# A change to a kernel

A Trainium2 kernel in Tile for eight cores. Each change is traced through the code before it is run; then its result is given, and at the end why.

## The inputs

From the reference program:

~~~python
kernel_name = 'mk_conv_preact_d2_conv_nhwc96_bfefe8'
~~~

The reference program's inputs, by name, type and shape, before any split over the cores:

~~~text
x: bfloat16 [8, 64, 64, 96]
L0_conv_in_proj_w: bfloat16 [384, 96]
L0_conv_conv_w: bfloat16 [192, 1, 3, 3]
L0_conv_conv_b: bfloat16 [192]
L0_conv_x_proj_w: bfloat16 [4, 38, 192]
L0_conv_dt_proj_w: bfloat16 [4, 192, 6]
L0_conv_dt_proj_b: bfloat16 [4, 192]
L0_conv_A_logs: bfloat16 [768, 16]
L0_conv_Ds: bfloat16 [768]
L0_conv_ln_g: bfloat16 [192]
L0_conv_ln_b: bfloat16 [192]
L0_conv_out_proj_w: bfloat16 [96, 192]
L1_conv_W1: bfloat16 [384, 96]
L1_conv_b1: bfloat16 [384]
L1_conv_W2: bfloat16 [96, 384]
L1_conv_b2: bfloat16 [96]
L1_conv_coef: bfloat16 [384, 3]
~~~

## The kernel

This version passes the check below.

~~~python
import numpy as np
import ml_dtypes
import concourse.bass as bass
from concourse import mybir
from concourse.libnrt import PhysicalAddress, get_dma_mask_from_physical, logical_to_physical_core_id
BF = mybir.dt.bfloat16
F32 = mybir.dt.float32
A = mybir.AluOpType
AF = mybir.ActivationFunctionType
PSUM = bass.MemoryType.PSUM
def input_shard_spec():
    return {"x": (("core_a", "core_b", "hbm"), None, None, None)}
def _resample():
    n = 128
    r = np.ones(n)
    r[33:96] = 0.0
    up = np.zeros((n, 64))
    for j in range(64):
        z = np.zeros(n)
        z[2 * j] = 1.0
        up[:, j] = np.fft.ifft(np.fft.fft(z) * 2 * r).real
    r[32] = 0.5
    r[96] = 0.5
    dn = np.zeros((64, n))
    for j in range(n):
        z = np.zeros(n)
        z[j] = 1.0
        dn[:, j] = np.fft.ifft(np.fft.fft(z) * r).real[::2]
    return up, dn
def _consts():
    up, dn = _resample()
    c = np.zeros((128, 840), np.float32)
    c[:, 0:128] = np.eye(128)
    c[0:64, 128:256] = up.T
    c[64:128, 128:256] = up.T
    c[:, 256:320] = dn.T
    m = -np.ones((128, 192), np.float32)
    m[np.arange(128), np.arange(128)] += 192
    c[:, 320:512] = m
    c[:, 512:576] = m[:, 128:192]
    m = -np.ones((128, 192), np.float32)
    m[np.arange(64), 128 + np.arange(64)] += 192
    m[64 + np.arange(64), 128 + np.arange(64)] += 192
    c[:, 576:768] = m
    c[:, 768:832] = m[:, 128:192]
    c[np.arange(128), 832 + np.arange(128) // 64 * 4 + np.arange(128) % 4] = 1.0
    g = np.zeros((96, 96), np.float32)
    for i in range(96):
        for j in range(96):
            if i // 3 == j // 3:
                g[i, j] = 1.0 / 3.0
    return c.astype(ml_dtypes.bfloat16), g
def kernel(tc, ins, outs):
    nc = tc.nc
    V, S, G, T = nc.vector, nc.scalar, nc.gpsimd, nc.tensor
    cnp, gnp = _consts()
    cd = nc.inline_tensor(cnp, name="kconst")
    gd = nc.inline_tensor(gnp, name="kgroup")
    x = ins["x"]
    out = outs[0]
    bc_d = [[nc.dram_tensor("bc_scratch%d%d" % (k, h), (2, 38, 1024), BF) for h in range(2)] for k in range(4)]
    dg_d = [nc.dram_tensor("diag_scratch%d" % i, (16, 128, 1024), BF) for i in range(2)]
    cb_d = nc.dram_tensor("cb_scratch", (4, 2048), BF)
    HL = 2048
    def small(pool, src, shape, name, rearr=None, f32=True, eng=None):
        t = pool.tile(shape, BF, name=name + "_b")
        (eng or nc.sync).dma_start(out=t[:], in_=src)
        if not f32:
            return t
        t2 = pool.tile(shape, F32, name=name)
        G.tensor_copy(t2[:], t[:])
        return t2
    with tc.tile_pool(name="res", bufs=1) as res:
        wcm = tc.tile_pool(name="w", bufs=1)
        wp = wcm.__enter__()
        xv = x.rearrange("b h w c -> (b h w) c")
        pcm = tc.tile_pool(name="pro", bufs=1)
        pp = pcm.__enter__()
        K = res.tile([128, 840], BF, name="K")
        x_sb = pp.tile([128, 32, 96], BF, name="x_sb")
        xpix = xv.rearrange("(p j) c -> p j c", p=128)
        win = pp.tile([128, 3, 96], BF, name="win")
        wr = pp.tile([128, 96], BF, name="wr")
        wi = ins["L0_conv_in_proj_w"]
        cw_m = wp.tile([128, 9], BF, name="cw_m")
        cw_r = wp.tile([128, 9], BF, name="cw_r")
        cwv = ins["L0_conv_conv_w"].rearrange("d a h w -> d (a h w)")
        nc.sync.dma_start(out=x_sb[:, 0:16, :], in_=xpix[:, 0:16, :])
        nc.scalar.dma_start(out=K[:, 0:128], in_=cd[:, 0:128])
        nc.scalar.dma_start(out=x_sb[:, 16:32, :], in_=xpix[:, 16:32, :])
        nc.sync.dma_start(out=win[:], in_=wi.rearrange("(j p) c -> p j c", p=128))
        nc.scalar.dma_start(out=cw_m[:], in_=cwv[0:128])
        nc.sync.dma_start(out=wr[0:64], in_=wi[128:192])
        nc.scalar.dma_start(out=cw_r[0:64], in_=cwv[128:192])
        nc.sync.dma_start(out=wr[64:128], in_=wi[128:192])
        nc.scalar.dma_start(out=cw_r[64:128], in_=cwv[128:192])
        ident = K[:, 0:128]
        UT = K[:, 128:256]
        DT = K[:, 256:320]
        Cm = K[:, 320:576]
        Cr = K[:, 576:832]
        G96 = res.tile([96, 96], F32, name="G96")
        nc.sync.dma_start(out=G96[:], in_=gd[:, :])
        nc.gpsimd.dma_start(out=K[:, 128:840], in_=cd[:, 128:840])
        sel8 = K[:, 832:840]
        ones = res.tile([128, 128], BF, name="ones")
        V.memset(ones[:], 1.0)
        sz_m = res.tile([128, 4096], BF, name="sz_m")
        sz_r = res.tile([128, 4096], BF, name="sz_r")
        Ym = res.tile([128, 4096], BF, name="Ym")
        Uw = res.tile([128, 4096], BF, name="Uw")
        Yr = Uw
        WG = res.tile([128, 4, 96], BF, name="WG")
        G.memset(WG[:], 0.0)
        W1T = res.tile([96, 384], BF, name="W1T")
        W2T = res.tile([128, 3, 96], BF, name="W2T")
        W1n = res.tile([128, 3, 96], BF, name="W1n")
        cb = wp.tile([128, 2], BF, name="cb_b")
        ln = wp.tile([128, 4], BF, name="ln_b")
        dtb_b = wp.tile([128, 6], BF, name="dtb_b")
        Dt_b = wp.tile([128, 6], BF, name="Dt_b")
        Al_b = wp.tile([128, 6, 16], BF, name="Al_b")
        cbv = ins["L0_conv_conv_b"].rearrange("(d o) -> d o", o=1)
        gv = ins["L0_conv_ln_g"].rearrange("(d o) -> d o", o=1)
        bv = ins["L0_conv_ln_b"].rearrange("(d o) -> d o", o=1)
        dbv = ins["L0_conv_dt_proj_b"].rearrange("k d -> d k")
        Dv = ins["L0_conv_Ds"].rearrange("(k d) -> d k", k=4)
        Av = ins["L0_conv_A_logs"].rearrange("(k d) n -> d k n", k=4)
        dwv = ins["L0_conv_dt_proj_w"].rearrange("k d r -> d k r")
        xp = pp.tile([38, 4, 192], BF, name="xp")
        dw = pp.tile([128, 6, 12], BF, name="dw")
        wo = pp.tile([96, 192], BF, name="wo")
        w2 = pp.tile([96, 384], BF, name="w2")
        V.memset(ln[:], 0.0)
        V.memset(dw[:], 0.0)
        sy, sc, gp = nc.sync, nc.scalar, nc.gpsimd
        sc.dma_start(out=cb[:, 0:1], in_=cbv[0:128])
        sy.dma_start(out=cb[0:64, 1:2], in_=cbv[128:192])
        sy.dma_start(out=cb[64:128, 1:2], in_=cbv[128:192])
        sy.dma_start(out=xp[:], in_=ins["L0_conv_x_proj_w"].rearrange("k c d -> c k d"))
        for o in range(2):
            sy.dma_start(out=Al_b[64 * o:64 * o + 64, 4:6, :], in_=Av[128:192, o:4:2, :])
        gp.dma_start(out=Al_b[:, 0:4, :], in_=Av[0:128])
        gp.dma_start(out=dw[:, 0:4, 0:6], in_=dwv[0:128])
        for o in range(2):
            sy.dma_start(out=dw[64 * o:64 * o + 64, 4:6, 6 * o:6 * o + 6], in_=dwv[128:192, o:4:2, :])
        with nc.allow_non_contiguous_dma(reason="tiny vectors"):
            for (dst, v) in ((dtb_b, dbv), (Dt_b, Dv)):
                gp.dma_start(out=dst[:, 0:4], in_=v[0:128])
                for o in range(2):
                    sy.dma_start(out=dst[64 * o:64 * o + 64, 4:6], in_=v[128:192, o:4:2])
        gp.dma_start(out=wo[:], in_=ins["L0_conv_out_proj_w"][:, :])
        gp.dma_start(out=W1n[:], in_=ins["L1_conv_W1"].rearrange("(j p) c -> p j c", p=128))
        gp.dma_start(out=w2[:], in_=ins["L1_conv_W2"][:, :])
        sy.dma_start(out=ln[:, 0:1], in_=gv[0:128])
        sy.dma_start(out=ln[0:64, 1:2], in_=gv[128:192])
        sy.dma_start(out=ln[:, 2:3], in_=bv[0:128])
        sy.dma_start(out=ln[0:64, 3:4], in_=bv[128:192])
        cbf = wp.tile([128, 2], F32, name="cbf")
        V.tensor_copy(cbf[:], cb[:])
        lnf = res.tile([128, 4], F32, name="lnf")
        V.tensor_copy(lnf[:], ln[:])
        dtb = wp.tile([128, 6], F32, name="dtb")
        V.tensor_copy(dtb[:], dtb_b[:])
        Dtf = wp.tile([128, 6], F32, name="Dtf")
        V.tensor_copy(Dtf[:], Dt_b[:])
        An = wp.tile([128, 96], F32, name="An")
        S.activation(An[:], Al_b[:].rearrange("p t n -> p (t n)"), AF.Exp)
        V.tensor_scalar(An[:], An[:], -1.0, None, A.mult)
        cwf_m = wp.tile([128, 9], F32, name="cwf_m")
        V.tensor_copy(cwf_m[:], cw_m[:])
        cwf_r = wp.tile([128, 9], F32, name="cwf_r")
        V.tensor_copy(cwf_r[:], cw_r[:])
        DD = wp.tile([128, 6, 128], BF, name="DD")
        for t in range(6):
            V.tensor_scalar(DD[:, t, :], ident, Dtf[:, t:t + 1], None, A.mult)
        Un = wp.tile([128, 4096], BF, name="Un")
        Yx = Un
        Ux = wp.tile([128, 4096], BF, name="Ux")
        XPT_m = wp.tile([128, 4, 38], BF, name="XPT_m")
        XPT_r = wp.tile([128, 4, 38], BF, name="XPT_r")
        G.memset(XPT_r[:], 0.0)
        G.memset(Ux[64:128], 0.0)
        dtT = wp.tile([12, 6, 128], BF, name="dtT")
        with tc.tile_pool(name="psP", bufs=8, space=PSUM) as psP:
            def pst(shape, dt=F32):
                return psP.tile(shape, dt, tag="p", name="pst")
            xT = pp.tile([96, 4096], BF, name="xT")
            xn = pp.tile([96, 66, 66], BF, name="xn")
            G.memset(xn[:], 0.0)
            st = pp.tile([96, 8, 6], F32, name="st")
            zt = pp.tile([128, 1024], BF, name="zt")
            G.memset(zt[:], 0.0)
            for i in range(2):
                nc.sync.dma_start(out=dg_d[i][:, :, :].rearrange("n p f -> p n f"), in_=zt[:].unsqueeze(1).broadcast_to([128, 16, 1024]))
            for g in range(4):
                pt = pst([96, 8, 128], BF)
                for j in range(8):
                    T.transpose(pt[:, j, :], x_sb[:, g * 8 + j, :], ident)
                S.copy(xT[:].rearrange("c (p j) -> c j p", j=32)[:, g * 8:g * 8 + 8, :], pt[:])
                for m in range(2):
                    V.bn_stats(st[:, 2 * g + m, :], pt[:, 4 * m:4 * m + 4, :].rearrange("c j p -> c (j p)"))
            mv = pp.tile([96, 2], F32, name="mv")
            V.bn_aggr(mv[:], st[:].rearrange("p a b -> p (a b)"))
            eps5 = wp.tile([128, 1], F32, name="eps5")
            V.memset(eps5[:], 1e-5)
            def group_stats(mv, pool, psget, nm):
                e2 = pool.tile([96, 2], F32, name=nm + "e2")
                V.tensor_copy(e2[:, 0:1], mv[:, 0:1])
                V.tensor_tensor(e2[:, 1:2], mv[:, 0:1], mv[:, 0:1], A.mult)
                V.tensor_tensor(e2[:, 1:2], e2[:, 1:2], mv[:, 1:2], A.add)
                pg = psget([96, 2])
                T.matmul(pg[:], lhsT=G96[:], rhs=e2[:], start=True, stop=True)
                gm = pool.tile([96, 4], F32, name=nm + "gm")
                V.tensor_copy(gm[:, 0:2], pg[:])
                V.tensor_tensor(gm[:, 2:3], gm[:, 0:1], gm[:, 0:1], A.mult)
                V.tensor_tensor(gm[:, 1:2], gm[:, 1:2], gm[:, 2:3], A.subtract)
                V.tensor_scalar(gm[:, 1:2], gm[:, 1:2], 1e-5, None, A.add)
                S.activation(gm[:, 3:4], gm[:, 1:2], AF.Sqrt)
                rs = pool.tile([96, 1], F32, name=nm + "rs")
                V.reciprocal(rs[:], gm[:, 3:4])
                return gm, rs
            gm, rs1 = group_stats(mv, pp, lambda s: pst(s), "g1")
            V.tensor_scalar(xn[:, 1:65, 1:65], xT[:].rearrange("p (h w) -> p h w", h=64), gm[:, 0:1], rs1[:, 0:1], A.subtract, A.mult)
            wt_nm = pp.tile([128, 9, 96], BF, name="wt_nm")
            wt_nr = pp.tile([128, 9, 96], BF, name="wt_nr")
            for t in range(9):
                V.tensor_scalar(wt_nm[:, t, :], win[:, 0, :], cwf_m[:, t:t + 1], None, A.mult)
                V.tensor_scalar(wt_nr[:, t, :], wr[:], cwf_r[:, t:t + 1], None, A.mult)
            wT_m = pp.tile([96, 9, 128], BF, name="wT_m")
            wT_r = pp.tile([96, 9, 128], BF, name="wT_r")
            for src, dst in ((wt_nm, wT_m), (wt_nr, wT_r)):
                for lo, hi in ((0, 8), (8, 9)):
                    pt = pst([96, 1024], BF)
                    for t in range(lo, hi):
                        T.transpose(pt[:, (t - lo) * 128:(t - lo + 1) * 128], src[:, t, :], ident)
                    S.copy(dst[:, lo:hi, :].rearrange("p a b -> p (a b)"), pt[:, 0:(hi - lo) * 128])
            wzT = pp.tile([96, 256], BF, name="wzT")
            pt = pst([96, 256], BF)
            T.transpose(pt[:, 0:128], win[:, 1, :], ident)
            T.transpose(pt[:, 128:256], win[:, 2, :], ident)
            V.tensor_copy(wzT[:, 0:192], pt[:, 64:256])
            V.tensor_copy(wzT[:, 192:256], pt[:, 192:256])
            pt = pst([128, 8, 38], BF)
            for i, k in enumerate((0, 2, 1, 3)):
                T.transpose(pt[:, i, :], xp[:, k, 0:128], ident[0:38, 0:38])
                T.transpose(pt[0:64, 4 + i, :], xp[:, k, 128:192], ident[0:38, 0:38])
            V.tensor_copy(XPT_m[:], pt[:, 0:4, :])
            V.tensor_copy(XPT_r[0:64], pt[0:64, 4:8, :])
            pt = pst([12, 6, 128], BF)
            for k in range(6):
                T.transpose(pt[:, k, :], dw[:, k, :], ident)
            V.tensor_copy(dtT[:], pt[:])
            pt = pst([128, 2, 96], BF)
            T.transpose(pt[:, 0, :], wo[:, 0:128], ident[0:96, 0:96])
            T.transpose(pt[0:64, 1, :], wo[:, 128:192], ident[0:96, 0:96])
            for m in range(2):
                V.tensor_scalar(WG[:, 2 * m, :], pt[:, 0, :], lnf[:, 2 * m:2 * m + 1], None, A.mult)
                V.tensor_scalar(WG[0:64, 2 * m + 1, :], pt[0:64, 1, :], lnf[0:64, 2 * m + 1:2 * m + 2], None, A.mult)
            pt = pst([96, 384], BF)
            for j in range(3):
                T.transpose(pt[:, j * 128:(j + 1) * 128], W1n[:, j, :], ident)
            V.tensor_copy(W1T[:], pt[:])
            pt = pst([128, 3, 96], BF)
            for j in range(3):
                T.transpose(pt[:, j, :], w2[:, j * 128:(j + 1) * 128], ident[0:96, 0:96])
            V.tensor_copy(W2T[:], pt[:])
            def nat8(ap, i):
                return ap.rearrange("p (t h w) -> p h w t", t=2, w=32)[:, 8 * i:8 * i + 8]
            def scatter(q, g):
                if q["mixed"]:
                    return
                base = dg_d[q["i"] % 2][g]
                dst = bass.AP(tensor=base.tensor, offset=base.offset, ap=[[1025, 128], [128, 8]])
                src = bc_d[q["k"]][q["c"]][1 - q["f"], 6 + g:7 + g, :].rearrange("o (b r) -> (o r) b", r=128)
                with nc.allow_non_contiguous_dma(reason="diagonals"):
                    nc.sync.dma_start(out=dst, in_=src)
            xd = pp.tile([76, 2, 4096], BF, name="xd")
            for i in range(8):
                sl = slice(i * 512, (i + 1) * 512)
                for m, wt in enumerate((wT_m, wT_r)):
                    pc = pst([128, 512])
                    for t in range(9):
                        dy, dx = t // 3, t % 3
                        T.matmul(pc[:], lhsT=wt[:, t, :], rhs=xn[:, 8 * i + dy:8 * i + dy + 8, dx:dx + 64], start=(t == 0), stop=(t == 8))
                    if m == 0:
                        S.activation(nat8(Un[:], i), pc[:].rearrange("p (h w t) -> p h w t", w=32, t=2), AF.Silu, bias=cbf[:, 0:1])
                    else:
                        S.activation(nat8(Ux[0:64], i), pc[0:64, :].rearrange("p (h w t) -> p h w t", w=32, t=2), AF.Silu, bias=cbf[0:64, 1:2])
                        ov = Ux[64:128, :].rearrange("p (t w h) -> p h t w", t=2, h=32)[:, 4 * i:4 * i + 4]
                        S.activation(ov, pc[64:128, :].rearrange("p (h t w) -> p h t w", t=2, w=64), AF.Silu, bias=cbf[64:128, 1:2])
                for m in range(2):
                    pc = pst([128, 512])
                    T.matmul(pc[:], lhsT=wzT[:, m * 128:m * 128 + 128], rhs=xn[:, 8 * i + 1:8 * i + 9, 1:65], start=True, stop=True)
                    S.activation((sz_m if m == 0 else sz_r)[:, sl], pc[:], AF.Silu)
                for m in range(2):
                    G.tensor_copy(Uw[:].rearrange("p (a w u h) -> p u h a w", a=2, w=32, u=2)[:, m, 4 * i:4 * i + 4],
                                  Un[:].rearrange("p (u h a w) -> p u h a w", u=2, a=2, w=32)[:, m, 4 * i:4 * i + 4])
                for m in range(2):
                    pc = pst([76, 512])
                    for (W_, U_, pn, fl) in ((XPT_m, Un, 128, True), (XPT_r, Ux, 128, False)):
                        rhs = U_[0:pn, :].rearrange("p (t i) -> p t i", t=2)[:, :, 256 * i:256 * i + 256] if m == 0 else nat8(U_[0:pn, :], i)
                        T.matmul(pc[:], lhsT=W_[0:pn, 2 * m:2 * m + 2, :].rearrange("p a b -> p (a b)"), rhs=rhs, start=fl, stop=not fl)
                    if m == 0:
                        V.tensor_copy(xd[:, 0, :].rearrange("p (t i) -> p t i", t=2)[:, :, 256 * i:256 * i + 256], pc[:].rearrange("p (t i) -> p t i", t=2))
                    else:
                        V.tensor_copy(xd[:, 1, :].rearrange("p (t w h) -> p h t w", t=2, h=32)[:, 4 * i:4 * i + 4], pc[:].rearrange("p (h t w) -> p h t w", t=2, w=64))
                def put(eng, k, h):
                    hs = slice(h * 1024, h * 1024 + 1024)
                    eng.dma_start(out=bc_d[k][h][:, :, :].rearrange("t r i -> r t i"), in_=xd[38 * (k // 2):38 * (k // 2) + 38, k % 2, :].rearrange("p (t i) -> p t i", t=2)[:, :, hs])
                if i == 3:
                    put(nc.sync, 0, 0)
                    put(nc.sync, 2, 0)
                    for n in range(16):
                        scatter(dict(i=0, k=0, c=0, f=0, mixed=False), n)
            put(nc.sync, 0, 1)
            put(nc.sync, 2, 1)
            for k in (1, 3):
                for h in range(2):
                    put(nc.sync, k, h)
        pcm.__exit__(None, None, None)
        HW2 = HL // 2
        def ym_w(t, w0, nw):
            return Ym[:].rearrange("p (u h t w) -> p t w u h", u=2, t=2, w=32)[:, t, w0 // 2:(w0 + nw) // 2]
        chunks = []
        for (t, k) in [(0, 0), (2, 2), (1, 1), (3, 3), (4, 0), (5, 2)]:
            back = k >= 2
            for ci, c in enumerate((1, 0) if back else (0, 1)):
                chunks.append(dict(i=len(chunks), t=t, k=k, back=back, c=c, ci=ci, mixed=t >= 4, U=Ux if t >= 4 else (Un if k % 2 == 0 else Uw)))
        zc = wp.tile([128, 2], BF, name="zc")
        V.memset(zc[:], 0.0)
        with tc.tile_pool(name="lp", bufs=2) as lp, tc.tile_pool(name="l3", bufs=3) as l3, \
                tc.tile_pool(name="l1", bufs=1) as l1, tc.tile_pool(name="l2", bufs=2) as l2, tc.tile_pool(name="l4", bufs=4) as l4, \
                tc.tile_pool(name="psA", bufs=2, space=PSUM) as psA, tc.tile_pool(name="psY", bufs=1, space=PSUM) as psY:
            def prep_load(q):
                t, k, c = q["t"], q["k"], q["c"]
                q["cs"] = cs = slice(c * HW2, (c + 1) * HW2)
                nj = 2 if q["mixed"] else 1
                w = 128 // nj
                q["dts"] = d_ = l1.tile([128, 2, HW2], BF, tag="dts", name="dts")
                for j in range(nj):
                    nc.sync.dma_start(out=d_[6 * j:6 * j + 6], in_=bc_d[k + j][c][:, 0:6, :].rearrange("t r i -> r t i"))
                if q["ci"] == 0:
                    q["hst"] = lp.tile([128, 16], BF, tag="hst", name="hst")
            def cb_load(q):
                k, cs = q["k"], q["cs"]
                nj = 2 if q["mixed"] else 1
                w = 128 // nj
                q["cbd"] = cbd = l1.tile([128, HW2], BF, tag="cbd", name="cbd")
                for j in range(nj):
                    nc.sync.dma_start(out=cbd[w * j:w * j + w, :], in_=cb_d[k + j:k + j + 1, cs].broadcast_to([w, HW2]))
            def cb_mul(q):
                V.tensor_tensor(q["cbd"][:], q["cbd"][:], q["du"][:, q["f"], :], A.mult)
            def prep(q, p):
                t, cs = q["t"], q["cs"]
                kk = 12 if q["mixed"] else 6
                if "dl" not in q:
                    q["dl"] = lp.tile([128, 2, HW2], F32, tag="dl", name="dl")
                    q["du"] = lp.tile([128, 2, HW2], BF, tag="du", name="du")
                    q["Uv"] = q["U"][:].rearrange("p (t i) -> p t i", t=2)[:, :, cs]
                pd = psA.tile([128, HW2], F32, tag="S", name="pd")
                for i in range(2):
                    sl = slice(i * 512, (i + 1) * 512)
                    T.matmul(pd[:, sl], lhsT=dtT[0:kk, t, :], rhs=q["dts"][0:kk, p, sl], start=True, stop=True)
                S.activation(q["dl"][:, p, :], pd[:], AF.Softplus, bias=dtb[:, t:t + 1])
                S.copy(q["du"][:, p, :], q["dl"][:, p, :])
            def prep2(q):
                q["d2"] = lp.tile([128, HW2], F32, tag="d2", name="d2")
                V.tensor_tensor(q["du"][:], q["du"][:], q["Uv"], A.mult)
                (G if q["mixed"] else V).tensor_tensor(q["d2"][:], q["dl"][:, 0, :], q["dl"][:, 1, :], A.add)
            def transpose_du(q):
                if q["mixed"]:
                    return
                q["duT"] = lp.tile([128, 8, 128], BF, tag="duT", name="duT")
                pt = psA.tile([128, HW2], F32, tag="S", name="pt")
                for m in range(8):
                    T.matmul(pt[:, m * 128:(m + 1) * 128], lhsT=q["du"][:, 1 - q["f"], m * 128:(m + 1) * 128], rhs=ident, start=True, stop=True)
                S.copy(q["duT"][:], pt[:].rearrange("p (a b) -> p a b", a=8))
            def bcast(dst, q, r, par):
                nj = 2 if q["mixed"] else 1
                w = 128 // nj
                for j in range(nj):
                    nc.sync.dma_start(out=dst[w * j:w * j + w], in_=bc_d[q["k"] + j][q["c"]][par, r:r + 2, :].rearrange("(o r) i -> o r i", o=1).broadcast_to([w, 2, HW2]))
            def two(name, pool=l2):
                return pool.tile([128, 2, HW2], BF, tag=name, name=name)
            def ldB(pr):
                pr["B"] = two("Bb")
                bcast(pr["B"], pr["q"], 6 + pr["n"], pr["q"]["f"])
            def ldD(pr, mixed):
                q, n = pr["q"], pr["n"]
                if q["mixed"] != mixed:
                    return
                pr["D"] = two("D")
                if mixed:
                    bcast(pr["D"], q, 6 + n, 1 - q["f"])
                else:
                    nc.sync.dma_start(out=pr["D"][:], in_=dg_d[q["i"] % 2][n:n + 2].rearrange("n p f -> p n f"))
            def ldCf(pr):
                pr["Cf"] = two("Cf")
                bcast(pr["Cf"], pr["q"], 22 + pr["n"], pr["q"]["f"])
            def ldCs(pr):
                pr["Cs"] = two("Cs")
                bcast(pr["Cs"], pr["q"], 22 + pr["n"], 1 - pr["q"]["f"])
            def asc(st):
                i = st["q"]["t"] * 16 + st["n"]
                return An[:, i:i + 1]
            def expa(st):
                pr = st["pr"]
                if st["m"] == 0:
                    pr["a"] = l2.tile([128, 2, 2, HW2], BF, tag="a", name="a")
                S.activation(pr["a"][:, st["m"]], st["q"]["dl"][:], AF.Exp, scale=asc(st))
            def expa2(st):
                st["a2"] = l3.tile([128, HW2], F32, tag="a2", name="a2")
                S.activation(st["a2"][:], st["q"]["d2"][:], AF.Exp, scale=asc(st))
            def rows2(ap):
                return ap.unsqueeze(1).broadcast_to([128, 2, HW2])
            def mulb(pr):
                q = pr["q"]
                pr["b"] = two("b")
                V.tensor_tensor(pr["b"][:], rows2(q["du"][:, q["f"], :]), pr["B"][:], A.mult)
                if q["mixed"]:
                    pr["bs"] = two("bs")
                    V.tensor_tensor(pr["bs"][:], rows2(q["du"][:, 1 - q["f"], :]), pr["D"][:], A.mult)
            def mule(pr):
                s_ = 1 - pr["q"]["f"]
                (V if pr["i"] == 0 else G).tensor_tensor(pr["b"][:], pr["a"][:, :, s_, :], pr["b"][:], A.mult)
            def pool_w(pr):
                return pr["q"]["mixed"] and pr["n"] in (4, 10)
            def mulw(pr):
                f = pr["q"]["f"]
                pr["w"] = l3.tile([128, 2, HW2], BF, tag="w", name="w")
                ms = slice(0, 1) if pool_w(pr) else slice(0, 2)
                V.tensor_tensor(pr["w"][:, ms], pr["a"][:, ms, f, :], pr["Cf"][:, ms], A.mult)
            def mulw_pool(pr):
                if pool_w(pr):
                    G.tensor_tensor(pr["w"][:, 1], pr["a"][:, 1, pr["q"]["f"], :], pr["Cf"][:, 1], A.mult)
            def pairsum(st):
                pr, q, o = st["pr"], st["q"], st["m"]
                st["S"] = psA.tile([128, HW2], F32, tag="S", name="ps")
                if not q["mixed"]:
                    for m in range(8):
                        sl = slice(m * 128, (m + 1) * 128)
                        T.matmul(st["S"][:, sl], lhsT=q["duT"][:, m, :], rhs=pr["D"][:, o, sl], start=(m % 4 == 0), stop=False)
                for (src, fl) in ((pr.get("bs"), True), (pr["b"], False)):
                    if src is None:
                        continue
                    for i in range(2):
                        sl = slice(i * 512, (i + 1) * 512)
                        T.matmul(st["S"][:, sl], lhsT=ident, rhs=src[:, o, sl], start=fl, stop=not fl)
            def carry_in(pr):
                q, n = pr["q"], pr["n"]
                pr["h"] = l3.tile([128, 2, HW2 + 2], BF, tag="h", name="h")
                c0 = HW2 + 1 if q["back"] else 0
                S.copy(pr["h"][:, :, c0], zc[:, 0:2] if q["ci"] == 0 else q["hst"][:, n:n + 2])
            def carry_out(pr):
                q = pr["q"]
                if q["ci"] == 0:
                    c0 = 1 if q["back"] else HW2
                    S.copy(q["hst"][:, pr["n"]:pr["n"] + 2], pr["h"][:, :, c0])
            def scan(st):
                q = st["q"]
                init = 0.0 if q["ci"] == 0 else q["hst"][:, st["n"]:st["n"] + 1]
                hm, a2, ps = st["pr"]["h"][:, st["m"], 1:HW2 + 1], st["a2"], st["S"]
                if not q["back"]:
                    V.tensor_tensor_scan(hm, a2[:], ps[:], init, A.mult, A.add)
                else:
                    V.tensor_tensor_scan(hm[:, ::-1], a2[:, ::-1], ps[:, ::-1], init, A.mult, A.add)
            def mulz(pr):
                hp = pr["h"][:, :, 2:HW2 + 2] if pr["q"]["back"] else pr["h"][:, :, 0:HW2]
                V.tensor_tensor(pr["w"][:], pr["w"][:], hp, A.mult)
            def mulv(pr):
                pr["v"] = two("v")
                (V if pr["i"] == NP - 1 else G).tensor_tensor(pr["v"][:], pr["h"][:, :, 1:HW2 + 1], pr["Cs"][:], A.mult)
            def ysum(pr, key):
                q, n = pr["q"], pr["n"]
                p = q["f"] if key == "w" else 1 - q["f"]
                if "y" not in q:
                    q["y"] = psY.tile([128, 2, HW2], F32, tag="y", name="y")
                for o in range(2):
                    for i in range(2):
                        sl = slice(i * 512, (i + 1) * 512)
                        T.matmul(q["y"][:, p, sl], lhsT=ident, rhs=pr[key][:, o, sl], start=(n + o == 0), stop=(n + o == 15))
            def extras(q):
                t, c, f, cs, y = q["t"], q["c"], q["f"], q["cs"], q["y"]
                w0 = c * 32
                for p in range(2):
                    for i in range(2):
                        sl = slice(i * 512, (i + 1) * 512)
                        gs = slice(c * HW2 + i * 512, c * HW2 + (i + 1) * 512)
                        acc = [(DD[:, t, :], q["Uv"][:, p, sl])]
                        if p == f:
                            acc.append((ident, q["cbd"][:, sl]))
                        if t == 2:
                            acc.append((ident, Ym[:].rearrange("p (t i) -> p t i", t=2)[:, p, gs]))
                        elif t in (1, 3):
                            acc.append((ident, ym_w(p, w0 + 16 * i, 16)))
                        elif t == 5:
                            acc.append((ident, Yx[:].rearrange("p (t i) -> p t i", t=2)[:, p, gs]))
                        for l_, r_ in acc:
                            T.matmul(y[:, p, sl], lhsT=l_, rhs=r_, start=False, stop=False)
            def finish(q):
                t, c, f, cs, y = q["t"], q["c"], q["f"], q["cs"], q["y"]
                w0 = c * 32
                for p in (f, 1 - f):
                    if t in (0, 2):
                        S.copy(Ym[:].rearrange("p (t i) -> p t i", t=2)[:, p, cs], y[:, p, :])
                    elif t in (1, 3):
                        S.copy(ym_w(p, w0, 32), y[:, p, :].rearrange("p (w u h) -> p w u h", u=2, h=32))
                    elif t == 4:
                        S.copy(Yx[:].rearrange("p (t i) -> p t i", t=2)[:, p, cs], y[:, p, :])
                    else:
                        S.copy(Yr[0:64].rearrange("p (t i) -> p t i", t=2)[:, p, cs], y[0:64, p, :])
                        o = Yr[64:128].rearrange("p (u h t w) -> p t w u h", u=2, t=2, w=32)[:, p, w0 // 2:w0 // 2 + 16]
                        i_ = y[64:128, p, :].rearrange("p (w u h) -> p w u h", u=2, h=32)
                        if q is chunks[-1]:
                            V.tensor_copy(o, i_)
                        else:
                            S.copy(o, i_)
            BC = [two("bs")[:, 0].rearrange("p (k c) -> p k c", k=4) for m in range(2)]
            def cb_ld(k):
                for m in range(2):
                    for h in range(2):
                        nc.sync.dma_start(out=BC[m][64 * h:64 * h + 64, k, :], in_=bc_d[k][h][k // 2, 6 + 16 * m:22 + 16 * m, :].rearrange("n (b c) -> (n b) c", c=256))
            def cb_all():
                V.tensor_tensor(BC[0], BC[0], BC[1], A.mult)
                pc = psA.tile([128, HW2], F32, tag="S", name="pc")
                for i in range(2):
                    T.matmul(pc[0:8, i * 512:(i + 1) * 512], lhsT=sel8, rhs=BC[0][:, 2 * i:2 * i + 2, :].rearrange("p a b -> p (a b)"), start=True, stop=True)
                cbr = BC[1][0:8]
                S.copy(cbr, pc[0:8, :].rearrange("p (a b) -> p a b", a=4))
                nc.sync.dma_start(out=cb_d[:, :].rearrange("k (b c) -> b k c", c=256), in_=cbr)
            pairs = [dict(q=q, n=2 * p) for q in chunks for p in range(8)]
            NP = len(pairs)
            for i, pr in enumerate(pairs):
                pr["i"] = i
                pr["st"] = [dict(pr=pr, q=pr["q"], m=m, n=pr["n"] + m) for m in range(2)]
            def at(fn, i, *a):
                if 0 <= i < NP:
                    fn(pairs[i], *a)
            def at1(fn, i, m):
                if 0 <= i < NP:
                    fn(pairs[i]["st"][m])
            E_ = mybir.EngineType
            with tc.manual_schedule(engines={E_.Activation, E_.DVE, E_.Pool, E_.PE, E_.SP}):
                for q in chunks:
                    q["f"] = 1 if q["back"] else 0
                for q in chunks:
                    if q["ci"] == 1:
                        q["hst"] = None
                q = chunks[0]
                prep_load(q)
                at(ldB, 0)
                at(ldD, 0, False)
                for p in (1 - q["f"], q["f"]):
                    prep(q, p)
                prep2(q)
                for P in range(-2, NP + 2):
                    ci, p = divmod(P, 8)
                    q = chunks[ci] if 0 <= ci < len(chunks) else None
                    nq = chunks[ci + 1] if 0 <= ci < len(chunks) - 1 else None
                    at(ldB, P + 3)
                    at(ldCf, P + 2)
                    at(ldCs, P)
                    at(ldD, P + 2, False)
                    at(ldD, P + 3, True)
                    if P >= 0 and nq is not None:
                        if p == 0:
                            if nq["ci"] == 1:
                                nq["hst"] = q["hst"]
                            prep_load(nq)
                        scatter(nq, 2 * p)
                        scatter(nq, 2 * p + 1)
                    if q is not None and p == 4:
                        cb_load(q)
                    if 1 <= P < 3:
                        cb_ld(2 * P - 2)
                        cb_ld(2 * P - 1)
                    at(ysum, P - 2, "v")
                    if P >= 9 and p == 1:
                        finish(chunks[ci - 1])
                    at(ysum, P - 1, "w")
                    if q is not None and p == 6:
                        extras(q)
                    at(carry_out, P - 1)
                    at1(expa2, P + 1, 0)
                    at1(expa, P + 2, 0)
                    at1(expa, P + 2, 1)
                    if P == -2:
                        transpose_du(chunks[0])
                    if P == 3:
                        cb_all()
                    if nq is not None:
                        if p == 2:
                            prep(nq, 1 - nq["f"])
                        if p == 4:
                            prep(nq, nq["f"])
                        if p == 6:
                            transpose_du(nq)
                    at1(expa2, P + 1, 1)
                    at(carry_in, P + 1)
                    at1(scan, P, 0)
                    at(mulw, P + 1)
                    at1(scan, P, 1)
                    at(mulz, P)
                    at(mulb, P + 2)
                    if nq is not None and p == 5:
                        prep2(nq)
                    if q is not None and p == 5:
                        cb_mul(q)
                    at(mule, P + 1)
                    at(mulw_pool, P + 1)
                    at(mulv, P - 1)
                    at1(pairsum, P + 1, 0)
                    at1(pairsum, P + 1, 1)
        wcm.__exit__(None, None, None)
        with tc.tile_pool(name="t1", bufs=1) as tp, \
                tc.tile_pool(name="psT", bufs=7, space=PSUM) as psT, tc.tile_pool(name="psG", bufs=1, space=PSUM) as psG:
            def ps(shape):
                return psT.tile(shape, F32, tag="t", name="ps")
            x1 = tp.tile([128, 97, 64], BF, name="x1")
            x_w = tp.tile([64, 64, 96], BF, tag="xF", name="x_w")
            nc.sync.dma_start(out=x_w[:], in_=x.rearrange("b h w c -> (b w) h c"))
            coef_b = tp.tile([128, 3, 3], BF, name="coef_b")
            nc.scalar.dma_start(out=coef_b[:], in_=ins["L1_conv_coef"].rearrange("(j p) k -> p j k", p=128))
            b1_b = tp.tile([128, 3], BF, name="b1_b")
            with nc.allow_non_contiguous_dma(reason="tiny vectors"):
                nc.sync.dma_start(out=b1_b[:], in_=ins["L1_conv_b1"].rearrange("(j p) -> p j", p=128))
            b2bc = tp.tile([97, 96], BF, name="b2bc")
            nc.scalar.dma_start(out=b2bc[96:97], in_=ins["L1_conv_b2"].rearrange("(o c) -> o c", o=1))
            E = tp.tile([128, 128, 96], BF, tag="Eg", name="E")
            G.memset(x1[64:128], 0.0)
            G.memset(x1[0:64, 96:97, :], 1.0)
            halfc = tp.tile([128, 1], BF, name="halfc")
            G.memset(halfc[:], 0.5)
            epsl = tp.tile([128, 1], F32, name="epsl")
            G.memset(epsl[:], 1e-5 * 192.0 * 192.0)
            coef = tp.tile([128, 3, 3], F32, name="coef")
            G.tensor_copy(coef[:], coef_b[:])
            b1f = tp.tile([128, 3], F32, name="b1f")
            G.tensor_copy(b1f[:], b1_b[:])
            W2a = tp.tile([128, 3, 96], BF, name="W2a")
            W2b = tp.tile([128, 3, 96], BF, name="W2b")
            for j in range(3):
                G.tensor_scalar(W2a[:, j, :], W2T[:, j, :], coef[:, j, 1:2], 1.0, A.mult, A.mult)
                G.tensor_scalar(W2b[:, j, :], W2T[:, j, :], coef[:, j, 2:3], 1.0, A.mult, A.mult)
            msm = tc.manual_schedule(engines={E_.Activation, E_.DVE, E_.Pool, E_.PE})
            msm.__enter__()
            t3m = tc.tile_pool(name="t3", bufs=3)
            t3 = t3m.__enter__()
            t3xm = tc.tile_pool(name="t3x", bufs=1)
            t3x = t3xm.__enter__()
            def par(ap, i):
                return ap.rearrange("p (t i) -> p t i", t=2)[:, :, i * 256:(i + 1) * 256]
            def nat(ap):
                return ap.rearrange("p (h w t) -> p t h w", t=2, w=32)
            def thw(ap):
                return ap.rearrange("p (t h w) -> p t h w", t=2, w=32)
            G.memset(E[64:128], 0.0)
            pgr = psG.tile([96, 97], F32, name="pgr")
            def centre(i):
                st = {}
                for m in range(2):
                    yc = ps([128, 512])
                    T.matmul(yc[:], lhsT=Cm[:, 128 * m:128 * m + 128], rhs=par(Ym[:], i), start=True, stop=False)
                    T.matmul(yc[:], lhsT=Cr[:, 128 * m:128 * m + 128], rhs=par(Yr[:], i), start=False, stop=True)
                    sq = t3.tile([128, 512], BF, tag="sq%d" % m, name="sq")
                    S.activation(nat(sq[:]), thw(yc[:]), AF.Square)
                    qt = t3.tile([128, 512], BF, tag="q%d" % m, name="qt")
                    V.tensor_tensor(nat(qt[:]), thw(yc[:]), nat((sz_m if m == 0 else sz_r)[:, i * 512:(i + 1) * 512]), A.mult)
                    st[m] = (sq, qt)
                return st
            xrs = []
            def offset(m):
                pr = ps([64, 4, 96])
                for j in range(4):
                    cs = slice((m * 4 + j) * 64, (m * 4 + j + 1) * 64)
                    T.matmul(pr[:, j, :], lhsT=sz_m[:, cs], rhs=WG[:, 2, :], start=True, stop=False)
                    T.matmul(pr[:, j, :], lhsT=sz_r[:, cs], rhs=WG[:, 3, :], start=False, stop=True)
                xr = t3x.tile([64, 4, 96], F32, name="xr%d" % m)
                S.copy(xr[:], pr[:])
                G.tensor_tensor(xr[:], xr[:], x_w[:, m * 4:m * 4 + 4, :], A.add)
                xrs.append(xr)
            def project(i, st):
                for hh in range(2):
                    h0 = i * 8 + hh * 4
                    xr = xrs[2 * i + hh]
                    pp_ = ps([64, 4, 97])
                    for j in range(4):
                        cs = slice((hh * 4 + j) * 64, (hh * 4 + j + 1) * 64)
                        for (o, n0, rm, rr) in ((0, 1, ones[:, 0:1], halfc[:]), (1, 96, WG[:, 0, :], WG[:, 1, :])):
                            dst = pp_[:, j, 96:97] if n0 == 1 else pp_[:, j, 0:96]
                            T.matmul(dst, lhsT=st[0][o][:, cs], rhs=rm, start=True, stop=False)
                            T.matmul(dst, lhsT=st[1][o][:, cs], rhs=rr, start=False, stop=True)
                    sd = t3.tile([64, 4], F32, tag="sd", name="sd")
                    S.activation(sd[:], pp_[:, :, 96], AF.Sqrt, scale=1.0 / 192.0, bias=epsl[0:64, 0:1])
                    rs = t3.tile([64, 4], F32, tag="rs", name="rs")
                    V.reciprocal(rs[:], sd[:])
                    for j in range(4):
                        V.scalar_tensor_tensor(x1[0:64, 0:96, h0 + j], pp_[:, j, 0:96], rs[:, j:j + 1], xr[:, j, :], A.mult, A.add)
            def gram(i):
                for h in range(8 * i, 8 * i + 8):
                    T.matmul(pgr[:], lhsT=x1[:, 0:96, h], rhs=x1[:, 0:97, h], start=(h == 0), stop=(h == 63))
            for m in range(16):
                offset(m)
            sts = {0: centre(0)}
            for i in range(8):
                if i < 7:
                    sts[i + 1] = centre(i + 1)
                if i > 1:
                    gram(i - 2)
                project(i, sts.pop(i))
            gram(6)
            gram(7)
            t3xm.__exit__(None, None, None)
            t3m.__exit__(None, None, None)
            tgm, t2m = tc.tile_pool(name="tg", bufs=1), tc.tile_pool(name="t2", bufs=2)
            tg, t2 = tgm.__enter__(), t2m.__enter__()
            upX = tg.tile([97, 128, 128], BF, name="upX")
            G.memset(upX[96:97], 1.0)
            ev = [0]
            def evac(o, i, engs=(0, 1)):
                e = engs[ev[0] % len(engs)]
                ev[0] += 1
                if e == 0:
                    S.copy(o, i)
                elif e == 1:
                    V.tensor_copy(o, i)
                else:
                    G.tensor_copy(o, i)
            for c4 in range(24):
                pu = ps([64, 4, 128])
                for j in range(4):
                    T.matmul(pu[:, j, :], lhsT=x1[:, c4 * 4 + j, :], rhs=UT, start=True, stop=True)
                evac(E[0:64, :, c4 * 4:c4 * 4 + 4].rearrange("p w c -> p c w"), pu[:], (0, 1))
                if c4 == 4:
                    e2 = tp.tile([96, 2], F32, name="e2")
                    dg = tp.tile([96, 96], F32, name="dg")
                    V.tensor_tensor(dg[:], pgr[:, 0:96], ident[0:96, 0:96], A.mult)
                    V.tensor_reduce(e2[:, 1:2], dg[:], mybir.AxisListType.X, A.add)
                    V.tensor_copy(e2[:, 0:1], pgr[:, 96:97])
                    pg2 = ps([96, 2])
                    T.matmul(pg2[:], lhsT=G96[:], rhs=e2[:], start=True, stop=True)
                    gm2 = tp.tile([96, 4], F32, name="gm2")
                    V.tensor_scalar(gm2[:, 0:2], pg2[:], 1.0 / 4096.0, None, A.mult)
                    V.tensor_tensor(gm2[:, 2:3], gm2[:, 0:1], gm2[:, 0:1], A.mult)
                    V.tensor_tensor(gm2[:, 1:2], gm2[:, 1:2], gm2[:, 2:3], A.subtract)
                    V.tensor_scalar(gm2[:, 1:2], gm2[:, 1:2], 0.0, 1e-5, A.max, A.add)
                    S.activation(gm2[:, 3:4], gm2[:, 1:2], AF.Sqrt)
                    r2 = tp.tile([96, 1], F32, name="r2")
                    V.reciprocal(r2[:], gm2[:, 3:4])
                    W1p = tp.tile([96, 384], BF, name="W1p")
                    V.tensor_scalar(W1p[:], W1T[:], r2[:, 0:1], None, A.mult)
                    mb = tp.tile([96, 1], BF, name="mb")
                    V.tensor_copy(mb[:], gm2[:, 0:1])
                if c4 == 12:
                    b1p = tp.tile([128, 3], F32, name="b1p")
                    v0 = tp.tile([128, 3], F32, name="v0")
                    pb = ps([128, 3])
                    for j in range(3):
                        T.matmul(pb[:, j:j + 1], lhsT=W1p[:, j * 128:(j + 1) * 128], rhs=mb[:], start=True, stop=True)
                    V.tensor_tensor(b1p[:], b1f[:], pb[:], A.subtract)
                    V.tensor_tensor(v0[:], b1p[:], coef[:, :, 1], A.mult)
                    V.tensor_tensor(v0[:], v0[:], coef[:, :, 0], A.add)
                    pq = ps([96, 96])
                    for j in range(3):
                        T.matmul(pq[:], lhsT=W1n[:, j, :], rhs=W2a[:, j, :], start=(j == 0), stop=(j == 2))
                    GT = tp.tile([97, 96], BF, name="GT")
                    V.tensor_scalar(GT[0:96], pq[:], r2[:, 0:1], None, A.mult)
                    vb = tp.tile([128, 3, 97], BF, name="vb")
                    for j in range(3):
                        V.tensor_scalar(vb[:, j, :], ones[:, 0:97], v0[:, j:j + 1], None, A.mult)
            for w4 in range(32):
                pu = ps([96, 4, 128])
                for j in range(4):
                    T.matmul(pu[:, j, :], lhsT=E[:, w4 * 4 + j, :], rhs=UT, start=True, stop=True)
                evac(upX[0:96, w4 * 4:w4 * 4 + 4, :], pu[:], (0, 1))
            pk = ps([97, 96])
            for j in range(3):
                T.matmul(pk[:], lhsT=vb[:, j, :], rhs=W2T[:, j, :], start=(j == 0), stop=(j == 2))
            V.tensor_tensor(GT[96:97, :], pk[96:97, :], b2bc[96:97, :], A.add)
            g = tp.tile([128, 96, 128], BF, tag="Eg", name="g")
            def hidden(w4):
                sq = t2.tile([128, 3, 512], BF, tag="sq", name="sq")
                ux = upX[0:96, w4 * 4:w4 * 4 + 4, :].rearrange("p w h -> p (w h)")
                for j in range(3):
                    ph = ps([128, 512])
                    T.matmul(ph[:], lhsT=W1p[:, j * 128:(j + 1) * 128], rhs=ux, start=True, stop=True)
                    if j == 1:
                        hb = t2.tile([128, 512], BF, tag="hb", name="hb")
                        V.tensor_scalar(hb[:], ph[:], b1p[:, j:j + 1], None, A.add)
                        G.tensor_tensor(sq[:, j, :], hb[:], hb[:], A.mult)
                    else:
                        S.activation(sq[:, j, :], ph[:], AF.Square, bias=b1p[:, j:j + 1])
                return sq
            def mix(w4, sq):
                pg = ps([128, 4, 96])
                for wj in range(4):
                    for j in range(3):
                        T.matmul(pg[:, wj, :], lhsT=sq[:, j, wj * 128:(wj + 1) * 128], rhs=W2b[:, j, :], start=(j == 0), stop=False)
                    T.matmul(pg[:, wj, :], lhsT=upX[:, w4 * 4 + wj, :], rhs=GT[:], start=False, stop=True)
                evac(g[:, :, w4 * 4:w4 * 4 + 4].rearrange("p c w -> p w c"), pg[:], (1, 1, 0))
            prev = hidden(0)
            for w4 in range(32):
                nxt = hidden(w4 + 1) if w4 < 31 else None
                mix(w4, prev)
                prev = nxt
            F = tp.tile([128, 96, 64], BF, tag="xF", name="F")
            oT = tp.tile([64, 64, 96], BF, tag="oT", name="oT")
            for c8 in range(12):
                pf = ps([128, 8, 64])
                for j in range(8):
                    T.matmul(pf[:, j, :], lhsT=g[:, c8 * 8 + j, :], rhs=DT, start=True, stop=True)
                evac(F[:, c8 * 8:c8 * 8 + 8, :], pf[:], (0, 1))
            for c8 in range(12):
                pf = ps([64, 8, 64])
                for j in range(8):
                    c = c8 * 8 + j
                    T.matmul(pf[:, j, :], lhsT=x1[:, c, :], rhs=ident[:, 0:64], start=True, stop=False)
                    T.matmul(pf[:, j, :], lhsT=F[:, c, :], rhs=DT, start=False, stop=True)
                evac(oT[:, :, c8 * 8:c8 * 8 + 8].rearrange("p w c -> p c w"), pf[:], (0, 1))
            msm.__exit__(None, None, None)
            t2m.__exit__(None, None, None)
            tgm.__exit__(None, None, None)
            tem = tc.tile_pool(name="te", bufs=1)
            te = tem.__enter__()
            every = te.tile([64, 8, 6144], BF, name="every")
            mine = oT[:].rearrange("p w c -> p (w c)")
            with tc.collective(replica_groups=[list(range(8))], shared_outs=[every[:]], sems=4) as cc:
                for arm in tc.SwitchCoreId([E_.Pool]):
                    me = arm.logical % 8
                    at_ = [PhysicalAddress.from_phys(logical_to_physical_core_id(arm.logical - me + r, arm.node_id_4), node_id=arm.node_id_4) for r in range(8)]
                    masks = [get_dma_mask_from_physical(p.phys, at_[0].phys) for p in at_]
                    for j in range(4):
                        ws = slice(j * 1536, j * 1536 + 1536)
                        if me:
                            cc.remote_dma(every[:, me, ws], mine[:, ws], remote_sem=cc.sems[j], pid=at_[0].pnc, routing_id=at_[0].rid, dma_engine_mask=masks[me])
                            continue
                        if j == 0:
                            cc.wait_entry_barrier(synchronizes=[every[:]])
                            nc.gpsimd.dma_start(out=out[0].rearrange("h w c -> h (w c)"), in_=mine)
                        cc.wait_inc(cc.sems[j], sum(bin(m).count("1") for m in masks[1:]), acquire=[every[:, :, ws]])
                        nc.gpsimd.dma_start(out=out[1:8, :, 16 * j:16 * j + 16, :].rearrange("b h w c -> h b (w c)"), in_=every[:, 1:8, ws])
            tem.__exit__(None, None, None)
~~~

## The check

Each version is built for the chip and then run in the instruction-level simulator with its race detector on. The run must end, and the outputs must be finite and agree with the reference within bounds. A version can fail by a data race, a semaphore race, a deadlock, NaN or inf, wrong values, a read of memory that it has not written, or a refusal by the build. The simulator fills memory that was never written with NaN and refuses most reads of bytes that still belong to an earlier tile. Tile gives a tile its slot at its first write; tiles of one tag take their slots in the order in which the code first writes them, while other ready work may be reordered; a deadlock over slots is found when the kernel is built.

## Change 1, to the kernel above

~~~diff
--- before.py
+++ after.py
@@ -363,7 +363,8 @@
                     sl = slice(i * 512, (i + 1) * 512)
                     T.matmul(pd[:, sl], lhsT=dtT[0:kk, t, :], rhs=q["dts"][0:kk, p, sl], start=True, stop=True)
                 S.activation(q["dl"][:, p, :], pd[:], AF.Softplus, bias=dtb[:, t:t + 1])
-                S.copy(q["du"][:, p, :], q["dl"][:, p, :])
+            def dl_copy(q):
+                S.copy(q["du"][:], q["dl"][:])
             def prep2(q):
                 q["d2"] = lp.tile([128, HW2], F32, tag="d2", name="d2")
                 V.tensor_tensor(q["du"][:], q["du"][:], q["Uv"], A.mult)
@@ -407,7 +408,7 @@
             def expa(st):
                 pr = st["pr"]
                 if st["m"] == 0:
-                    pr["a"] = l2.tile([128, 2, 2, HW2], BF, tag="a", name="a")
+                    pr["a"] = l3.tile([128, 2, 2, HW2], BF, tag="a", name="a")
                 S.activation(pr["a"][:, st["m"]], st["q"]["dl"][:], AF.Exp, scale=asc(st))
             def expa2(st):
                 st["a2"] = l3.tile([128, HW2], F32, tag="a2", name="a2")
@@ -428,7 +429,7 @@
                 return pr["q"]["mixed"] and pr["n"] in (4, 10)
             def mulw(pr):
                 f = pr["q"]["f"]
-                pr["w"] = l3.tile([128, 2, HW2], BF, tag="w", name="w")
+                pr["w"] = l3.tile([128, 2, HW2], BF, tag="w", name="w")[:]
                 ms = slice(0, 1) if pool_w(pr) else slice(0, 2)
                 V.tensor_tensor(pr["w"][:, ms], pr["a"][:, ms, f, :], pr["Cf"][:, ms], A.mult)
             def mulw_pool(pr):
@@ -467,10 +468,10 @@
                     V.tensor_tensor_scan(hm[:, ::-1], a2[:, ::-1], ps[:, ::-1], init, A.mult, A.add)
             def mulz(pr):
                 hp = pr["h"][:, :, 2:HW2 + 2] if pr["q"]["back"] else pr["h"][:, :, 0:HW2]
-                V.tensor_tensor(pr["w"][:], pr["w"][:], hp, A.mult)
+                V.tensor_tensor(pr["w"], pr["w"], hp, A.mult)
             def mulv(pr):
-                pr["v"] = two("v")
-                (V if pr["i"] == NP - 1 else G).tensor_tensor(pr["v"][:], pr["h"][:, :, 1:HW2 + 1], pr["Cs"][:], A.mult)
+                pr["v"] = v = pr["h"][:, :, 1:HW2 + 1]
+                (V if pr["i"] == NP - 1 else G).tensor_tensor(v, v, pr["Cs"][:], A.mult)
             def ysum(pr, key):
                 q, n = pr["q"], pr["n"]
                 p = q["f"] if key == "w" else 1 - q["f"]
@@ -553,8 +554,9 @@
                 at(ldD, 0, False)
                 for p in (1 - q["f"], q["f"]):
                     prep(q, p)
+                dl_copy(q)
                 prep2(q)
-                for P in range(-2, NP + 2):
+                for P in range(-3, NP + 2):
                     ci, p = divmod(P, 8)
                     q = chunks[ci] if 0 <= ci < len(chunks) else None
                     nq = chunks[ci + 1] if 0 <= ci < len(chunks) - 1 else None
@@ -583,21 +585,21 @@
                         extras(q)
                     at(carry_out, P - 1)
                     at1(expa2, P + 1, 0)
-                    at1(expa, P + 2, 0)
-                    at1(expa, P + 2, 1)
+                    at1(expa, P + 3, 0)
+                    at1(expa, P + 3, 1)
                     if P == -2:
                         transpose_du(chunks[0])
-                    if P == 3:
+                    at(carry_in, P + 1)
+                    at1(expa2, P + 1, 1)
+                    if P == 4:
                         cb_all()
                     if nq is not None:
-                        if p == 2:
+                        if p == 3:
                             prep(nq, 1 - nq["f"])
                         if p == 4:
-                            prep(nq, nq["f"])
+                            dl_copy(nq)
                         if p == 6:
                             transpose_du(nq)
-                    at1(expa2, P + 1, 1)
-                    at(carry_in, P + 1)
                     at1(scan, P, 0)
                     at(mulw, P + 1)
                     at1(scan, P, 1)
@@ -611,6 +613,8 @@
                     at(mulw_pool, P + 1)
                     at(mulv, P - 1)
                     at1(pairsum, P + 1, 0)
+                    if nq is not None and p == 3:
+                        prep(nq, nq["f"])
                     at1(pairsum, P + 1, 1)
         wcm.__exit__(None, None, None)
         with tc.tile_pool(name="t1", bufs=1) as tp, \
~~~

### Trace

1. The hunks in order.
- `prep` loses its per-half `S.copy` into `du`. A new `dl_copy` copies both halves, `dl` [128,2,1024] F32 into `du` BF.
- `a` moves from `l2` (2 slots) to `l3` (3 slots), 8 KiB each.
- `pr["w"]` now holds an access pattern instead of the tile, and `mulz` drops its `[:]`.
- `mulv` writes in place on `h[:, :, 1:HW2+1]`. The tag `v` (2 slots of 4 KiB) disappears.
- `dl_copy(q)` runs before the loop, and the loop starts at P = -3.
- `expa` goes from P+2 to P+3. `carry_in` moves ahead of the second `expa2`. `cb_all` goes from P == 3 to P == 4. The first `prep` moves to p == 3, and `dl_copy(nq)` comes at p == 4.
- The second `prep` moves to p == 3, between the two `pairsum` calls, on PSUM tag `S` (2 slots).

2. Space. `a` grows by 8 KiB per partition (4·1024·2 bytes, one more slot). Removing `v` returns 2·2·1024·2 = 8 KiB. The net change is zero.

3. Does `du` hold data before its readers? For chunk 0, both `prep` calls, then `dl_copy(q)`, then `prep2(q)`. For later chunks, `prep` runs twice at p = 3, `dl_copy(nq)` at p = 4, `prep2(nq)` at p = 5 and `transpose_du(nq)` at p = 6. `mulb` for the next chunk's pair 0 runs at p = 6. The `du` tile is created in `prep` but first written by `dl_copy`, and `prep2` multiplies it only afterwards. `q["Uv"]` is set in the first `prep`. The order holds.

4. Does `expa` at P+3 reach `dl` too early? At p = 5, P+3 is pair 0 of the next chunk. Both Softplus writes were issued on ScalarE at p = 3. `d2` is needed by `expa2` for P+1 at p = 7, and `prep2` wrote it at p = 5. Both are in time.

5. Slots of `a`. At iteration P the tile for pair P+3 takes the slot of pair P. Its readers, `mulw`, `mule` and `mulw_pool`, ran in iteration P-1 through `at(mulw, P + 1)` and its companions. None of them waits on the new `expa`, so no cycle forms here.

6. `w` as an access pattern. `pr["w"][:, ms]`, `pr["w"][:, 1]` and `pr[key][:, o, sl]` all slice a pattern of shape [128,2,1024]. `BC` already takes `two("bs")[:, 0]` before that tile's first write. The indexing is legal.

7. In-place `mulv`: does anything read the raw `h` afterwards?
- `mulz` for pair P runs in iteration P, and `mulv` for that pair in iteration P+1.
- `carry_out` reads column HW2 or 1, which lies inside the overwritten range. `at(carry_out, P - 1)` precedes `at(mulv, P - 1)` in the same iteration, so Tile orders the Pool write after that ScalarE read.
- Pool reads and writes the same SBUF elements one for one; source and destination coincide exactly.

8. Lifetime of `h`. `carry_in` for P+1 in iteration P takes the slot of P-2, whose last reader is now `at(ysum, P - 2, "v")`. That PE work sits at the head of iteration P and depends on Pool's `mulv` from iteration P-1. ScalarE waits only on earlier work, so there is no cycle.

9. PSUM tag `S` at p = 3. The first-write order is pd1, S(P+1,0), pd2, S(P+1,1).
- pd1 needs `scan(P,0)`, which needs `carry_in`, `expa2` and `pairsum` from iteration P-1.
- S(P+1,0) needs `scan(P,1)` or Softplus of pd1, depending on the slot.
- pd2 needs Softplus of pd1.
- S(P+1,1) needs Softplus of pd2 or `scan(P+1,0)`, depending on the slot. Neither waits on S(P+1,1) itself. PE, ScalarE and VectorE all make progress.

10. The new first trip, P = -3. divmod gives (-1, 5), so `q` and `nq` are None. `at(ldB, P + 3)` loads pair 0 a second time, after the explicit `at(ldB, 0)`. The first tile is then dead and `pr["B"]` names the second. With two slots of `Bb`, `ldB(1)` at P = -2 reuses the dead one. That is redundant but harmless. `expa(0)` reads `dl` of chunk 0, which is ready. At the other end, P = NP+1, all out-of-range calls are guarded.

11. `cb_all` at P == 4: who reads `cb_d`, and when? The writer is the last line of `cb_all`, `nc.sync.dma_start(out=cb_d[:, :]..., in_=cbr)`. The reader is `cb_load`: `in_=cb_d[k + j:k + j + 1, cs].broadcast_to(...)`. `cb_load` is called at `if q is not None and p == 4`. For P = 4, divmod(4, 8) = (0, 4), so `q = chunks[0]`, k = 0 and columns 0:1024 are read. In the loop body this line stands above `if 1 <= P < 3`, and therefore well above `if P == 4: cb_all()`. With `cb_all` at P == 3 the store came one iteration before the load. Now the load comes first in the same trip.

12. Could the schedule swap them back? Both DMAs are on `nc.sync`, and `manual_schedule` lists `E_.SP`, so SP issues them as written. Tile sees a read followed by a write, hence it makes the store wait for the load, never the reverse. No earlier instruction writes `cb_d`; it is created by `nc.dram_tensor("cb_scratch", ...)` and has only this store. Chunk 0's `cbd` therefore holds unwritten DRAM, which is NaN in the simulator.

13. Where does it go? At P = 5 `cb_mul` multiplies `cbd` by `du[:, f, :]` on VectorE, giving NaN. At P = 6 `extras` adds it to `y` through `(ident, q["cbd"][:, sl])`. `finish` copies `y` into `Ym`, which feeds the later tail. Chunk 1 loads at P = 12, after the store, and is fine.

14. Weighing. The one fault found is certain on every schedule: chunk 0's `cb_load` precedes the only write of `cb_d`. The bytes are fresh DRAM, not another tile's, and the accesses are ordered, so neither a race nor a slot refusal is expected. The expected first sign is NaN, in `cb_mul` or already in the load; the alternative label would be an unwritten read. The other moves close. The forecast is failure by NaN.

Verdict before the run: it produces NaN or inf (chance of passing: 3 in 100).

### Result

The version produced NaN or inf.

~~~text
concourse.bass_interp.WorkerFailure: Worker process crashed during simulation: 1 (exit code 1), 2 (exit code 1), 3 (exit code 1), 4 (exit code 1), 5 (exit code 1), 6 (exit code 1), 7 (exit code 1), 8 (exit code 1)
Worker 1 raised bass_rust.NonfiniteError: cb_scratch has 131072 nan elements, 100%
(The other workers' errors are in this exception's `raised`, and on stderr.)
~~~

## Trying a fix

Steps 11 and 12 found it: `cb_scratch`, 131072 NaN elements of 100%, is the whole allocation, read before its only store. The repair must put chunk 0's load after `cb_all`; delaying `cb_load` to p == 5 keeps the new place of `cb_all`.

~~~diff
--- before.py
+++ after.py
@@ -573,5 +573,5 @@
                         scatter(nq, 2 * p)
                         scatter(nq, 2 * p + 1)
-                    if q is not None and p == 4:
+                    if q is not None and p == 5:
                         cb_load(q)
                     if 1 <= P < 3:
~~~

The store is issued at P == 4 and the first load at P == 5, so Tile makes the load wait for it. `cb_mul` comes later in that trip and `extras` at p == 6. The single `cbd` slot is free since the previous chunk's `extras`. Only SP order changes, with no added space or PSUM tile. The remaining risk is a fault in the in-place `mulv` or a chunk boundary that the NaN hid; the traced orders make that small. Chance of passing: 90 in 100.

The patched version passed the check.

The run confirms that loading `cbd` at p == 5 cures the fault and that the rest of the change passes with it; the patched version was not run on a chip. The try's "is the whole allocation" is false: `cb_d` is (4, 2048), 8192 elements, and 131072 is the load's 128 × 1024 broadcast. For all twelve chunks the load gives up its one-trip lead over `cb_mul`. `cb_all` at P == 3 is another place to mend.

## Why change 1 failed

The deciding rule is the code's program order: Tile orders a later write after an earlier read, and never turns the two round. In the first kernel, `cb_all` at P == 3 put the store one trip ahead of the load.

On a chip (not run) the printed order would do harm too: chunk 0 would take whatever the scratch last held, and `extras` adds it into `y`.

The trace in hindsight. The forecast before the first run was right. Steps 11 and 12 decided it, and both hold; the recount of step 2 agrees as well: `a` gains 8 KiB and `v` returns 8 KiB.

Step 14 left open whether the NaN shows "in `cb_mul` or already in the load"; the name `cb_scratch` in the message settles it for the load. The patched version changes one line against the failing one, the test `p == 4` above `cb_load(q)`, so the in-place `mulv`, the three slots of `a`, the new `prep` places and `cb_all` at P == 4 passed the check together there.

To carry over. When the producer or a consumer of DRAM scratch is moved in a hand-scheduled loop, compute for the store and for the first load the trip and the place within the body, and check that the store still stands first.
